# A change to a kernel

A Trainium2 kernel in raw Bass. Each change is traced through the code before it is run; then its result is given, and at the end why.

## The inputs

The reference program's inputs, by name, type and shape:

~~~text
x: float32 [12500, 32]
src: int32 [200000]
dst: int32 [200000]
edge_attr3_2x32: float32 [200000, 2, 32]
L0_gnn_W_l_in: float32 [64, 32]
L0_gnn_b_l_in: float32 [64]
L0_gnn_W_r_in: float32 [64, 32]
L0_gnn_W_l_out: float32 [32, 64]
L0_gnn_b_l_out: float32 [32]
L0_gnn_W_r_out: float32 [32, 64]
L1_gnn_W1: float32 [32, 32]
L1_gnn_b1: float32 [32]
L1_gnn_W2s: float32 [32, 64]
L1_gnn_b2s: float32 [64]
L1_gnn_W2d: float32 [32, 64]
L1_gnn_b2d: float32 [64]
L1_gnn_attn: float32 [1, 2, 32]
~~~

## The kernel

This version passes the check below. Parts that the changes do not touch are left out, as marked.

~~~python
import concourse.bass as bass
from concourse import mybir
from concourse.alu_op_type import AluOpType as ALU
from contextlib import ExitStack
F32 = mybir.dt.float32
I32 = mybir.dt.int32
BF16 = mybir.dt.bfloat16
F16 = mybir.dt.float16
ACT = mybir.ActivationFunctionType
AX = mybir.AxisListType
DVE_ENGINE = [mybir.EngineType.DVE]
SP_ENGINE = [mybir.EngineType.SP]
P = 128
# ... lines 14 to 17 left out
SLOTS = 4
SG = 2
ST = SG * K
IG = SLOTS * SG
F = 32
HID = 64
H = 2
ROW = HID + H
PART = 7
BEFORE = 3
SROWS = 64
BIG = 1.0e38
EPS = 1e-5
# ... lines 31 to 41 stand in the diff
        tile = 0
        for span, tiles, per_block, per_bank in CLASSES:
            for _ in range(tiles // per_block):
                block, first = len(self.blocks), len(self.units)
                banks, step = [], 2 if span == per_bank else 1
                for t in range(tile, tile + per_block, step):
                    item = len(self.items)
                    self.items.append({"tiles": list(range(t, t + step)), "span": span, "first": None})
# ... lines 50 to 52 left out
                for u in range(len(banks) // 2):
                    pair = banks[2 * u:2 * u + 2]
                    for item, _, _ in pair:
                        if self.items[item]["first"] is None:
                            self.items[item]["first"] = len(self.units)
                        self.items[item]["last"] = len(self.units)
                    self.units.append({"banks": pair, "block": block, "column": 2 * u * per_bank,
                                       "per_bank": per_bank})
# ... lines 61 to 83 stand in the diff
                n += 1
        assert n == count
        return at
# ... lines 87 to 89 left out
    rows = groups // K
# ... lines 91 to 96 left out
class Link:
    def __init__(self, engine, sem):
        self.engine, self.sem, self.count, self.base = engine, sem, 0, 0
    def __call__(self, instruction):
        instruction.then_inc(self.sem, 1)
        self.count += 1
        self.engine.wait_ge(self.sem, self.base + self.count)
    def iteration(self, i, per_iteration, before):
        self.base, self.count = i * per_iteration + before, 0
    def after(self, total):
# ... lines 107 to 109 left out
def build(nc, x, src, dst, edge_attr, wl_in, bl_in, wr_in, wl_out, bl_out, wr_out,
          w1, b1, w2s, b2s, w2d, b2d, attn, out):
    N, E = x.shape[0], src.shape[0]
    IT, G, J, NCH = sizes(N, E)
    LONG = K * GROUP
    NK = NCH * K
    FULLJ, RESTJ = E // LONG, E % LONG
    assert J <= P and RESTJ % K == 0 and N % K == 0
    y_dram = nc.dram_tensor("y_scratch", (NCH * GROUP, F), F32, kind="Internal").ap()
# ... lines 119 to 126 left out
    def skewed(engine, chunks, lags, step, unroll=2, peel=0):
# ... lines 128 to 137 left out
    with ExitStack() as whole:
        def sb(name, shape, dt=F32, ctx=whole):
            return ctx.enter_context(nc.sbuf_tensor(name, shape, dt))
        by_slot = {stage: [whole.enter_context(nc.semaphore(f"{stage}_gathered{s}")) for s in range(SLOTS)]
                   for stage in ("sum_x", "sum_y", "scores")}
        alone = {stage: whole.enter_context(nc.semaphore(f"{stage}_gathered"))
                 for stage in ("all_x", "all_y", "scores", "messages")}
        spent = []
        def new_sem(ctx, name):
            sem = ctx.enter_context(nc.semaphore(name))
            spent.append(sem.num)
            return sem
# ... lines 150 to 152 left out
                def _(dve):
                    dve.sem_clear(range(min(spent), max(spent) + 1))
            spent.clear()
        ident = sb("ident", [P, P])
# ... lines 157 to 161 left out
        w_out_t = sb("w_out_t", [HID, HID])
# ... lines 163 to 165 left out
        scratch = sb("scratch", [P, 16400])
# ... lines 167 to 172 left out
        head = Head()
        HB, T1 = len(head.blocks), HEAD_TILES
        JH = -(-T1 // 16)
# ... lines 176 to 181 stand in the diff
        head_key, at = scratch[:, at:at + HT], at + HT
        head_low, at = scratch[:, at:at + HT], at + HT
        count_up, at = scratch[:, at:at + WIDEST * NK // 2].bitcast(F16), at + WIDEST * NK // 2
        sums, at = scratch[:, at:at + 2 * F].rearrange("p (w f) -> p w f", w=2), at + 2 * F
        places, at = scratch[:, at:at + 2 * WINDOW].rearrange("p (w q) -> p w q", w=2), at + 2 * WINDOW
        lows, at = scratch[:, at:at + RING * P].bitcast(BF16).rearrange("p (i w q) -> p i w q", i=RING, w=2), at + RING * P
        assert at <= 16400
        flat_rest = rest[:, :, :, :].rearrange("p c k f -> p (c k) f")
# ... lines 190 to 194 left out
        flat_nodes = nodes[:, :, :, :].rearrange("p c k f -> p (c k) f")
        with ExitStack() as ctx:
# ... lines 197 to 206 left out
            w_rows = sb("w_rows", [HID, 4, HID], F32, ctx)
# ... lines 208 to 214 left out
            lowest = sb("lowest", [P, 1], F32, ctx)
            bad = sb("bad", [P, 5], F32, ctx)
            steps = scratch[:, 3 * LONG:4 * LONG]
# ... lines 218 to 224 stand in the diff
            start_row, limit_row = spare[0:1, 0:HT], spare[0:1, HT:2 * HT]
            of_class = lambda at: spare[0:1, at:at + len(CLASSES) * P].rearrange("a (c q) -> a c q", q=P)
            within_f = of_class(2 * HT)
            within_i, spread_i = (scratch[0:rows, at:at + len(CLASSES) * P].bitcast(I32)
# ... lines 229 to 258 left out
            turned = new_sem(ctx, "turned")
            turned_used = new_sem(ctx, "turned_used")
            w_turned = new_sem(ctx, "w_turned")
# ... lines 262 to 268 left out
            def _(pool):
# ... lines 270 to 277 left out
                pool.iota(count_i, [[1, WIDEST * NK]], base=0, channel_multiplier=0).then_inc(within_made, 1)
# ... lines 279 to 281 left out
                for i, (span, _, per_block, _) in enumerate(CLASSES):
                    pool.iota(spread_i[:, i, 0:per_block * span].rearrange("p (t d) -> p t d", d=span),
                              [[1, per_block], [0, span]], base=0, channel_multiplier=-1).then_inc(within_made, 1)
# ... lines 285 to 321 left out
            def _(act):
# ... lines 323 to 340 left out
                for span, tiles, per_block, _ in CLASSES:
                    blocks = tiles // per_block
# ... lines 343 to 349 left out
            def _(dve):
                link = Link(dve, link_sem)
                last = min(96, FULLJ // 32 * 32)
# ... lines 353 to 366 left out
                dve.wait_ge(turned, 1)
# ... lines 368 to 370 left out
                dve.wait_ge(turned, 2)
# ... lines 372 to 394 left out
                for span, tiles, per_block, _ in CLASSES:
                    blocks = tiles // per_block
# ... lines 397 to 414 left out
                dve.wait_ge(within_made, 3 + 2 * len(CLASSES))
                dve.tensor_copy(count_up, count_i)
                dve.tensor_scalar(spread_f, spread_i, 0, None, ALU.is_equal)
                dve.wait_ge(columns_loaded, len(CLASSES) * 16)
# ... lines 419 to 421 left out
                link(dve.tensor_copy(within[:, :], ps_w[:, 0, 0:len(CLASSES)]))
                link(dve.tensor_copy(head_rel[:, :], ps_w[:, 1, 0:HB]))
                b = 0
# ... lines 425 to 431 stand in the diff
                dve.memset(mark[:, :], 1.0).then_inc(head_placed, 1)
                dve.wait_ge(win_spread, 1)
# ... lines 434 to 470 left out
                for first in (0, ROW):
                    link(dve.tensor_tensor(linear[:, :], w_node[:, first:first + HID], attn_whole[0:F + 1, :], ALU.mult))
                    link(dve.tensor_scalar(linear[:, :], linear[:, :], SLOPE, None, ALU.mult))
                    link(dve.tensor_reduce(w_node[:, first + HID:first + ROW],
                                           linear[:, :].rearrange("p (h f) -> p h f", h=H), AX.X, ALU.add))
# ... lines 476 to 483 stand in the diff
                for which in range(2):
                    if which:
# ... lines 486 to 490 left out
                    t.then_inc(turned, 1)
# ... lines 492 to 506 left out
                pe.matmul(ps_s[:, 1, 0:T1 - 512], ones[0:1, :], limit_row[0:1, 512:T1], start=True, stop=True)\
                  .then_inc(limits_spread, 1)
                pe.wait_ge(within_ready, 1)
                for i in range(len(CLASSES)):
# ... lines 511 to 517 stand in the diff
                pe.matmul(ps_w[:, 1, 0:HB], ones[0:1, :], head_win_f[0:1, :], start=True, stop=True)\
                  .then_inc(head_spread, 1)
                pe.wait_ge(head_placed, 1)
# ... lines 521 to 536 stand in the diff
                cells = ring[:, 0:RING * WIDEST * NK].rearrange("p (i q) -> p i q", i=RING)
                ps_c = [ctx.enter_context(nc.psum_tensor(f"{tag}_ps_c{i}", [P, 2, 512], F32)) for i in range(2)]
                ps_d = ctx.enter_context(nc.psum_tensor(f"{tag}_ps_d", [P, 512], F32))
                ps_w = ctx.enter_context(nc.psum_tensor(f"{tag}_ps_w", [2 * F, 512], F32))
# ... lines 541 to 550 stand in the diff
                    for i in range(slots):
                        s = i % SLOTS
                        if i >= SLOTS:
                            pool.wait_ge(summed, i - SLOTS + 1)
                        pool.sem_inc(opened, 1)
                        for t in range(ST):
                            g, k = (n0 + i) * SG + t // K, t % K
                            pool.indirect_dma_start(
# ... lines 559 to 569 stand in the diff
                            part = u // 4
                            act.activation(parts[:, :, part * F:(part + 1) * F], carry, ACT.Copy).then_inc(cut, 1)
                        c, odd = divmod(u - TURN, 2)
                        if values is not None and 0 <= c < NCH and not odd:
                            act.wait_ge(turned, c + 1)
                            act.activation(table_a[F:2 * F, c * GROUP:(c + 1) * GROUP]
                                           .rearrange("f (p k) -> f k p", k=K),
                                           ps_w[F:2 * F, :].rearrange("f (k p) -> f k p", k=K), ACT.Copy)\
# ... lines 578 to 583 stand in the diff
                        act.activation(
                            counts[:, b % 2, :, unit["column"]:unit["column"] + 2 * q]
                            .rearrange("p a (h d) -> p h a d", h=2),
                            ps_c[u % 2][:, :, 0:q * NK].rearrange("p h (d a) -> p h a d", a=NK),
# ... lines 588 to 602 stand in the diff
                        if values is not None and 0 <= c < NCH and not odd:
                            if c:
                                pe.wait_ge(placed, c)
                            for k in range(K):
# ... lines 607 to 625 stand in the diff
                                pe.wait_ge(head_added, b)
                            pe.matmul(ps_w[0:F, 0:WINDOW], sums[0:columns, b % 2, :], places[0:columns, b % 2, :],
                                      start=True, stop=True).then_inc(windowed, 1)
                        for i in taken.get(step, ()):
                            pe.wait_ge(onehot_ready, i + 1)
                            if i >= 2:
                                pe.wait_ge(tail_added, (i - 1) * SG)
# ... lines 633 to 637 left out
                            m.then_inc(summed, 1)
                @block.vector
                def _(dve):
                    def make_onehot(i):
                        if i >= 2:
                            dve.wait_ge(summed, i - 1)
                        dve.tensor_tensor(
                            onehot[:, i % 2, :, :], wide(iota[:, :], 1, [P, ST, WINDOW]),
                            wide(dst_rel[:, (n0 + i) * SG:(n0 + i + 1) * SG, :].rearrange("p g k -> p (g k)"), 2,
# ... lines 647 to 654 stand in the diff
                                              head_key[:, tile:tile + 1], None, ALU.is_equal)
# ... lines 656 to 668 stand in the diff
                            dve.wait_ge(cut, step // 4 + 1)
# ... lines 670 to 685 stand in the diff
                            dve.wait_ge(windowed, b + 1)
                            if tail:
                                dve.wait_ge(tail_added, tail)
                            if b:
                                dve.wait_ge(head_added, b)
                            to = table_a[0:F, bass.ds(first, WINDOW)]
                            dve.tensor_tensor(to, to, ps_w[0:F, 0:WINDOW], ALU.add).then_inc(head_added, 1)
                            added = b + 1
                        for i in taken.get(step, ()):
                            if i + 1 < slots:
                                make_onehot(i + 1)
                            if i % SLOTS == 0:
                                last = min(G, (n0 + i + SLOTS) * SG)
# ... lines 699 to 701 left out
                            dve.wait_ge(summed, i + 1)
                            for g in range(SG):
                                if tail:
                                    dve.wait_ge(tail_added, tail)
                                if added:
                                    dve.wait_ge(head_added, added)
                                to = table_a[0:F, bass.ds(starts[i % SLOTS * SG + g], WINDOW)]
                                dve.tensor_tensor(to, to, ps_g[i % 2][:, g, :], ALU.add).then_inc(tail_added, 1)
# ... lines 710 to 717 left out
        def done(engine, instruction, sem, count):
            instruction.then_inc(sem, 1)
            engine.wait_ge(sem, count)
        def general_sum(tag, rows, table, slots, fill):
            with ExitStack() as ctx:
                rel = sb(f"{tag}_rel", [P, ST], F32, ctx)
                ps = ctx.enter_context(nc.psum_tensor(f"{tag}_ps", [rows, WINDOW], F32))
                sem = lambda n: new_sem(ctx, f"{tag}_{n}")
                zeroed, begun, dst_in, asked, onehot_ready, summed, added, stepped = map(sem, (
# ... lines 727 to 736 left out
                def _(sp):
                    def body(n, left):
                        sp.wait_ge(asked, n + 1)
                        sp.dma_start(rel[:, :], dcol_dram[:, bass.ds(n * ST, ST)]).then_inc(dst_in, 16)
                        programs["sync"](sp, n, left)
                    over(sp, body)
                @block.gpsimd
                def _(pool):
                    def body(n, left):
                        programs["gpsimd"](pool, n)
                    over(pool, body)
                @block.scalar
                def _(act):
                    def body(n, left):
                        programs["scalar"](act, n)
                    if "scalar" in programs:
                        over(act, body)
                @block.tensor
                def _(pe):
                    def body(n, left):
                        pe.wait_ge(programs["filled"], (n + 1) * programs["signals"])
                        pe.sem_inc(begun, 1)
                        with pe.Fori(0, NB) as b:
                            pe.wait_ge(onehot_ready, n * NB + b + 1)
                            for t in range(ST):
                                m = pe.matmul(ps[:, :], gath[:, 0, t, 0:rows], onehot[:, 0, t, :],
                                              start=(t == 0), stop=(t == ST - 1))
                            m.then_inc(summed, 1)
                    over(pe, body)
# ... lines 766 to 812 left out
                def _(sp):
                    with only_if_general(sp):
                        with sp.Fori(0, NS) as n:
                            sp.wait_ge(asked, n + 1)
                            sp.dma_start(near[:, :], dcol_dram[:, bass.ds(n * ST, ST)]).then_inc(dst_in, 16)
                        sp.wait_ge(scored, 1)
                        sp.dma_start(e_dram.rearrange("(g p k) h -> p g (k h)", p=P, k=K),
                                     general_e.rearrange("p g k h -> p g (k h)")).then_inc(stored, 16)
                        sp.wait_ge(stored, 16)
                @block.gpsimd
                def _(pool):
                    with only_if_general(pool):
                        with pool.Fori(0, NS) as n:
                            pool.wait_ge(indices, n + 1)
                            pool.sem_inc(opened, 1)
                            for end, table in enumerate((fs_dram, fd_dram)):
                                for t in range(ST):
                                    pool.indirect_dma_start(
                                        out=gath[:, end, t, 0:table.shape[1]], out_offset=None, in_=table,
                                        in_offset=bass.IndirectOffsetOnAxis(ap=idx_buf[:, end, t:t + 1], axis=0),
                                    ).then_inc(gathered, 16)
# ... lines 834 to 855 left out
        def general_softmax():
            with ExitStack() as ctx:
# ... lines 858 to 872 left out
                def _(sp):
                    with only_if_general(sp):
                        for s in passes:
                            with sp.Fori(0, J) as q:
                                sp.wait_ge(s["asked"], q + 1)
                                sp.dma_start(scratch[:, 0:H * LONG],
                                             e_dram.rearrange("(j q) h -> j (q h)", q=LONG)[bass.ds(q, 1), :]
                                             .to_broadcast([P, H * LONG])).then_inc(s["rows_in"], 16)
                                sp.dma_start(dst_all, drow_dram[bass.ds(q, 1), :].to_broadcast([P, LONG]))\
                                  .then_inc(s["rows_in"], 16)
                        sp.wait_ge(stats_ready, 1)
                        sp.dma_start(nd_dram.rearrange("(b p) c -> p b c", p=P), stats[:, :, :]).then_inc(stored, 16)
                        sp.wait_ge(stored, 16)
                @block.scalar
                def _(act):
                    with only_if_general(act):
                        s = passes[1]
                        with act.Fori(0, J) as q:
                            with act.Fori(0, NB) as b:
                                act.wait_ge(s["centred"], q * NB + b + 1)
                                act.activation(val, val, ACT.Exp).then_inc(s["exp"], 1)
                @block.gpsimd
                def _(pool):
                    with only_if_general(pool):
                        pool.iota(idx_buf[:, 0, 0:1], [[0, 1]], base=0, channel_multiplier=1).then_inc(number_in, 1)
                @block.vector
                def _(dve):
                    link = Link(dve, link_sem)
                    with only_if_general(dve):
# ... lines 902 to 905 left out
                        for which, s in enumerate(passes):
                            with dve.Fori(0, J) as q:
# ... lines 908 to 911 left out
                                with dve.Fori(0, NB) as b:
# ... lines 913 to 918 left out
                                    sums = stats[:, bass.ds(b, 1), H:2 * H].rearrange("p b h -> p (b h)")
# ... lines 920 to 923 left out
                                    op, kept = (ALU.add, sums) if which else (ALU.max, tops)
                                    done(dve, dve.tensor_reduce(found[:, :], val, AX.X, op), s["found"], step)
                                    done(dve, dve.tensor_tensor(kept, kept, found[:, :], op), s["kept"], step)
                                    done(dve, dve.tensor_scalar(number[:, :], number[:, :], float(P), None, ALU.add),
                                         s["stepped"], step)
                        sums = stats[:, :, H:2 * H]
# ... lines 930 to 932 left out
        def messages():
            gathered = alone["messages"]
            def fill(ctx, asked):
                near = sb("general_near", [P, ST], F32, ctx)
                exps = sb("general_exps", [P, ST, H], F32, ctx)
                weight = sb("general_weight", [P, ST, H], F32, ctx)
                sem = lambda n: new_sem(ctx, f"gm_{n}")
                near_in, indices, opened, filled, r_in, link_sem, less, exp_done, centred, msg_exp = map(sem, (
# ... lines 941 to 945 left out
                def on_sync(sp, n, left):
                    sp.dma_start(near[:, :], dcol_dram[:, bass.ds(n * ST, ST)]).then_inc(near_in, 16)
                    for g in range(SG):
                        parts = min(P, max(0, left - g * GROUP) // K)
# ... lines 950 to 969 left out
                def on_vector(dve, n):
# ... lines 971 to 990 left out
                    dve.tensor_tensor(heads(en), heads(en), over(weight[:, :, :]), ALU.mult).then_inc(centred, 1)
                    dve.wait_ge(msg_exp, n + 1)
                    link(dve.tensor_reduce(weight[:, :, :], heads(en), AX.X, ALU.add))
                    link(dve.reciprocal(weight[:, :, :], weight[:, :, :]))
                    dve.tensor_tensor(heads(en), heads(en), over(weight[:, :, :]), ALU.mult).then_inc(filled, 1)
                return {"vector": on_vector, "gpsimd": on_gpsimd, "sync": on_sync, "scalar": on_scalar,
                        "filled": filled, "signals": 1}
# ... lines 998 to 1004 stand in the diff
            y_sb, left = (scratch[:, i * NK * F:(i + 1) * NK * F].rearrange("p (a f) -> p a f", f=F) for i in range(2))
            hid = scratch[0:HID, at:at + 2 * GROUP].rearrange("p (w k q) -> p w k q", w=2, k=K)
            ps_h = [ctx.enter_context(nc.psum_tensor(f"ps_h{i}", [HID, K, P], F32)) for i in range(2)]
            ps_y = [ctx.enter_context(nc.psum_tensor(f"ps_y{i}", [P, K, HID], F32)) for i in range(2)]
            sem = lambda n: new_sem(ctx, f"n0_{n}")
            h_summed, h_ready, y_summed, y_used, y_stored, cut, less = map(
                sem, ("h_summed", "h_ready", "y_summed", "y_used", "y_stored", "cut", "less"))
# ... lines 1012 to 1054 left out
            def _(dve):
                def take_off(g, part):
                    rows = spans[g]
                    dve.wait_ge(cut, g * 3 + part + 1)
                    dve.tensor_tensor(left[:, rows, :], (left if part else y_sb)[:, rows, :],
                                      parts[:, rows, part * F:(part + 1) * F], ALU.subtract).then_inc(less, 1)
# ... lines 1061 to 1071 left out
            def _(pool):
                for c in range(NCH):
                    pool.wait_ge(h_summed, c + 1)
                    pool.memset(table_a[0:F, c * GROUP:(c + 1) * GROUP], 0.0)
            @block.sync
            def _(sp):
                for g in range(len(spans)):
                    sp.wait_ge(y_used, (g + 1) * SPAN)
                    sp.dma_start(y_dram[g * SPAN * GROUP:(g + 1) * SPAN * GROUP, :]
# ... lines 1081 to 1087 stand in the diff
        def layer_norm(dve, act_sqrt, sqrt_done, link, v, work, mean, var, result):
            link(dve.tensor_reduce(mean[:, :], v, AX.X, ALU.add))
# ... lines 1090 to 1097 left out
        with ExitStack() as ctx:
# ... lines 1099 to 1105 left out
            sem = lambda n: new_sem(ctx, f"n1_{n}")
            (staged, bias_loaded, turned, link_sem, var_ready, sqrt_done, x1_ready, x_turned, x_copied, f_summed,
             f_copied, r_copied) = map(sem, (
                "staged", "bias_loaded", "turned", "link", "var_ready", "sqrt_done", "x1_ready", "x_turned",
                "x_copied", "f_summed", "f_copied", "r_copied"))
            stored = [sem(f"stored{i}") for i in range(2)]
            flat_rest = rest[:, :, :, :].rearrange("p c k f -> p (c k) f")
            with ExitStack() as part:
# ... lines 1114 to 1116 left out
                def _(sp):
                    sp.dma_start(bl_out_b[:, :], bl_out.rearrange("(a f) -> a f", a=1).to_broadcast([P, F]))\
                      .then_inc(bias_loaded, 16)
                    sp.wait_ge(bias_loaded, 16)
                @block.tensor
                def _(pe):
                    for c in range(NCH):
                        for k in range(K):
                            t = pe.transpose(ps[:, c * K + k, :], table_a[0:F, c * GROUP + k:(c + 1) * GROUP:K],
                                             ident[0:F, 0:F])
                    t.then_inc(turned, 1)
                @block.scalar
                def _(act):
                    act.wait_ge(var_ready, 1)
                    act.activation(var[:, :], var[:, :], ACT.Sqrt).then_inc(sqrt_done, 1)
                @block.vector
                def _(dve):
                    link = Link(dve, link_sem)
                    link(dve.tensor_tensor(flat_nodes, flat_nodes, flat_rest, ALU.add))
                    dve.wait_ge(bias_loaded, 16)
                    link(dve.tensor_tensor(flat_nodes, flat_nodes, wide(bl_out_b[:, :], 1, [P, NK, F]), ALU.add))
                    dve.wait_ge(turned, 1)
                    link(dve.tensor_tensor(flat_nodes, flat_nodes, ps[:, :, :], ALU.add))
                    layer_norm(dve, var_ready, sqrt_done, link, flat_nodes, work, mean, var, flat_nodes)
                    dve.memset(xt[F:F + 1, :, :, :], 1.0)
# ... lines 1142 to 1197 left out
            def _(pool):
                pool.memset(table_a[0:HID, :], 0.0)
                pool.memset(e_tab[:, :, :, :], 0.0)
            @block.sync
            def _(sp):
                def step(c, par, lo, hi):
                    if inside(NCH, lo, hi, 0):
                        sp.wait_ge(f_copied, c + 1)
                        for which, table in enumerate((fs_dram, fd_dram)):
                            sp.dma_start(table[bass.ds(c * GROUP, GROUP), :].rearrange("(p k) f -> p (k f)", k=K),
                                         fsd[:, par, which, :, :].rearrange("p k f -> p (k f)")).then_inc(stored[par], 16)
                skewed(sp, NCH, 0, step)
                sp.wait_ge(stored[0], (NCH + 1) // 2 * 32)
                sp.wait_ge(stored[1], NCH // 2 * 32)
# ... lines 1212 to 1243 left out
            weight = sb("weight", [P, SLOTS, ST * H], F32, ctx)
            bias = sb("bias", [P, SLOTS, ST * H], F32, ctx)
            total = sb("total", [P, SLOTS, ST * H], F32, ctx)
            ends = sb("ends", [P, 4], F32, ctx)
# ... lines 1248 to 1256 left out
            def sem(n):
                return new_sem(ctx, f"e_{n}")
# ... lines 1259 to 1261 left out
            onehot_ready, opened = sem("onehot_ready"), sem("opened")
# ... lines 1263 to 1271 left out
             added) = map(sem, ("multiplied", "top_ready", "bias_ready", "exp_done", "sum_ready", "rec_ready",
                                "msg_ready", "oh_msg_ready", "summed", "added"))
# ... lines 1274 to 1729 left out
        with ExitStack() as ctx:
# ... lines 1731 to 1742 left out
            def _(pe):
                for g, rows in enumerate(spans):
                    if g >= 4:
                        pe.wait_ge(taken_in, g - 3)
                    for i, a in enumerate(range(rows.start, rows.stop)):
                        c, k = divmod(a, K)
                        to = ps[g % 4 * 2 + i // 16][:, i % 16 * F:(i % 16 + 1) * F]
                        m = pe.matmul(to, table_a[0:HID, c * GROUP + k:(c + 1) * GROUP:K], w1_twice[:, :], start=True,
                                      stop=True)
                    m.then_inc(projected, 1)
            @block.scalar
            def _(act):
                for g, rows in enumerate(spans):
                    act.wait_ge(var_ready, g + 1)
                    act.activation(var[:, rows], var[:, rows], ACT.Sqrt).then_inc(sqrt_done, 1)
            @block.vector
            def _(dve):
                link = Link(dve, link_sem)
                def centre(g, rows):
                    v, m = flat_rest[:, rows, :], mean[:, rows]
                    dve.wait_ge(projected, g + 1)
                    for half, lo, hi in ((0, 0, 16), (1, 16, SPAN * K)):
                        part = flat_rest[:, rows.start + lo:rows.start + hi, :]
                        added = dve.tensor_tensor(part, part, ps[g % 4 * 2 + half][:, 0:(hi - lo) * F]
# ... lines 1767 to 1786 left out
            def _(sp):
                full, sent = N // GROUP, 0
                for g in range(len(spans)):
                    lo, hi = g * SPAN, min((g + 1) * SPAN, full)
                    sp.wait_ge(out_ready, g + 1)
                    sp.dma_start(out[lo * GROUP:hi * GROUP, :].rearrange("(c p k) f -> p c (k f)", p=P, k=K),
                                 nodes[:, lo:hi, :, :].rearrange("p c k f -> p c (k f)")).then_inc(stored, 16)
                    sent += 16
                left = (N - full * GROUP) // K
                sp.dma_start(out[full * GROUP:N, :].rearrange("(p k) f -> p (k f)", k=K),
                             nodes[0:left, full, :, :].rearrange("p k f -> p (k f)")).then_inc(stored, 16)
                sp.wait_ge(stored, sent + 16)
# ... lines 1799 to 1801 left out
def kernel(**inputs):
# ... lines 1803 to 1807 left out
    for name in _INS:
        a = np.ascontiguousarray(inputs[name])
        arrays[f"in_{name}"] = a
        args.append(nc.dram_tensor(f"in_{name}", a.shape, mybir.dt.from_np(a.dtype), kind="ExternalInput").ap())
# ... lines 1812 to 1814 left out
~~~

## The check

Each version is built for the chip and then run in the instruction-level simulator with its race detector on. The run must end, and the outputs must be finite and agree with the reference within bounds. A version can fail by a data race, a semaphore race, a deadlock, NaN or inf, wrong values, a read of memory that it has not written, or a refusal by the build. The simulator fills memory that was never written with NaN and refuses most reads of bytes that still belong to an earlier tile.

## Change 1, to the kernel above

~~~diff
--- before.py
+++ after.py
@@ -31,11 +31,13 @@
 SLOPE = 0.2
 CLAMPED = "set-up clamps the starts"
 NOWHERE = 1 << 20
-CLASSES = ((4, 224, 32, 4), (8, 288, 16, 4), (12, 280, 10, 4), (16, 56, 8, 4))
+CLASSES = ((4, 224, 32, 4), (8, 288, 16, 4), (12, 280, 10, 4), (16, 184, 8, 4))
+FIRST_TILES = 848
 HEAD_TILES = sum(tiles for _, tiles, _, _ in CLASSES)
 WIDEST = max(span for span, _, _, _ in CLASSES)
 RING = 4
 LEAD = 2
+QUARTERS = 4
 class Head:
     def __init__(self):
         self.blocks, self.units, self.items = [], [], []
@@ -61,23 +63,40 @@
                 self.blocks.append({"tile": tile, "tiles": per_block, "span": span, "columns": per_block * span,
                                     "first": first, "end": len(self.units)})
                 tile += per_block
-        self.steps = len(self.units) + 8
-        self.products, self.parts_at, self.window_at, self.add_at = {}, {}, {}, {}
-        for b, block in enumerate(self.blocks):
-            after = block["end"]
-            if b + 1 < len(self.blocks):
-                length = self.blocks[b + 1]["end"] - after - 2
+        self.first_blocks = sum(block["tile"] < FIRST_TILES for block in self.blocks)
+class Plan:
+    def __init__(self, head, read, blocks):
+        self.read, self.blocks = read, head.blocks[:blocks]
+        self.first_unit = head.blocks[read]["first"]
+        self.first_item = head.units[self.first_unit]["banks"][0][0]
+        self.end_unit = head.blocks[blocks - 1]["end"]
+        self.end_item = head.units[self.end_unit - 1]["banks"][1][0] + 1
+        self.products, self.parts_at, self.window_at, self.add_at, self.unit_at = {}, {}, {}, {}, {}
+        self.weight = [2350.0] * (QUARTERS * read)
+        for b in range(read):
+            for i in range(QUARTERS):
+                self.products.setdefault(b * QUARTERS + i, []).append((b, i, QUARTERS))
+            self.ends(b, (b + 1) * QUARTERS)
+        for u in range(self.first_unit, self.end_unit):
+            self.unit_at[len(self.weight)] = u
+            self.weight.append(900.0)
+        for b in range(read, blocks):
+            after = QUARTERS * read + head.blocks[b]["end"] - self.first_unit
+            if b + 1 < blocks:
+                length = head.blocks[b + 1]["end"] - head.blocks[b]["end"] - 2
             else:
                 length = 4
             for i in range(length):
                 self.products.setdefault(after + i, []).append((b, i, length))
-            self.parts_at.setdefault(after + length + 1, []).append(b)
-            self.window_at.setdefault(after + length + 2, []).append(b)
-            self.add_at.setdefault(after + length + 3, []).append(b)
+            self.ends(b, after + length + 1)
+        self.steps = len(self.weight) + 8
+    def ends(self, b, after):
+        self.parts_at.setdefault(after, []).append(b)
+        self.window_at.setdefault(after + 1, []).append(b)
+        self.add_at.setdefault(after + 2, []).append(b)
     def slots(self, count):
-        weight = [2 * unit["per_bank"] for unit in self.units]
-        whole, at, n, done = sum(weight), {}, 0, 0
-        for u, w in enumerate(weight):
+        whole, at, n, done = sum(self.weight), {}, 0, 0
+        for u, w in enumerate(self.weight):
             done += w
             while n < count and done * (count + 1.5) >= whole * (n + 1.5):
                 at.setdefault(u, []).append(n)
@@ -176,6 +195,7 @@
         assert T1 % ST == 0 and NK * 5 <= 512
         HT = JH * 16
         COUNTS = NK * P
+        count_dram = nc.dram_tensor("count_scratch", (head.first_blocks, P, NK * P), BF16, kind="Internal").ap()
         head_win = sb("head_win", [1, HB], I32)
         head_rel = sb("head_rel", [P, HB])
         at = COUNTS
@@ -218,7 +238,7 @@
             reach = scratch[:, 4 * LONG:4 * LONG + G * K]
             bad_row = sb("bad_row", [1, P], F32, ctx)
             ps_t = ctx.enter_context(nc.psum_tensor("ps_t", [P, 16, P], F32))
-            ps_w = ctx.enter_context(nc.psum_tensor("ps_w", [P, 8, 64], F32))
+            ps_w = ctx.enter_context(nc.psum_tensor("ps_w", [P, 4, 128], F32))
             ps_b = ctx.enter_context(nc.psum_tensor("ps_b", [P, 512], F32))
             ps_s = ctx.enter_context(nc.psum_tensor("ps_starts", [P, 2, 512], F32))
             spare = e_tab[:, :, :, :].rearrange("p g k h -> p (g k h)")[:, len(CLASSES) * P:]
@@ -425,7 +445,7 @@
                 for i, (span, tiles, per_block, _) in enumerate(CLASSES):
                     blocks = tiles // per_block
                     columns = head_rel[0:per_block * span, b:b + blocks]
-                    dve.scalar_tensor_tensor(columns, ps_w[0:per_block * span, 6, b:b + blocks],
+                    dve.scalar_tensor_tensor(columns, ps_w[0:per_block * span, 3, b:b + blocks],
                                              within[0:per_block * span, i:i + 1],
                                              columns, ALU.add, ALU.subtract)
                     b += blocks
@@ -476,8 +496,8 @@
                 dve.wait_ge(w_turned, 1)
                 dve.tensor_copy(w_in_t[0:F, :], ps_w[0:F, 2, 0:HID])
                 dve.tensor_copy(w_in_t[F:2 * F, :], ps_w[F:2 * F, 2, 0:HID])
-                dve.tensor_copy(w_out_t[:, 0:F], ps_w[0:HID, 4, 0:F])
-                dve.tensor_copy(w_out_t[:, F:HID], ps_w[0:HID, 5, 0:F])
+                dve.tensor_copy(w_out_t[:, 0:F], ps_w[0:HID, 2, HID:HID + F])
+                dve.tensor_copy(w_out_t[:, F:HID], ps_w[0:HID, 2, HID + F:2 * HID])
             @block.tensor
             def _(pe):
                 pe.wait_ge(rows_ready, 1)
@@ -511,7 +531,7 @@
                     pe.transpose(ps_w[:, 0, i:i + 1], within_f[0:1, i, :], ident[0:1, 0:1])
                 b = 0
                 for i, (span, tiles, per_block, _) in enumerate(CLASSES):
-                    pe.matmul(ps_w[0:per_block * span, 6, b:b + tiles // per_block],
+                    pe.matmul(ps_w[0:per_block * span, 3, b:b + tiles // per_block],
                               spread_f[0:per_block, i, 0:per_block * span],
                               column_f[0:per_block, b:b + tiles // per_block], start=True, stop=True)
                     b += tiles // per_block
@@ -521,16 +541,20 @@
                 pe.wait_ge(w_loaded, 15 * 16)
                 pe.transpose(ps_w[0:F, 2, 0:HID], w_rows[0:HID, 0, 0:F], ident[0:HID, 0:HID])
                 pe.matmul(ps_w[F:2 * F, 2, 0:HID], w_rows[0:HID, 1, 0:F], ident[0:HID, 0:HID], start=True, stop=True)
-                pe.transpose(ps_w[0:HID, 4, 0:F], w_rows[0:F, 2, :], ident[0:F, 0:F])
-                pe.transpose(ps_w[0:HID, 5, 0:F], w_rows[0:F, 3, :], ident[0:F, 0:F]).then_inc(w_turned, 1)
+                pe.transpose(ps_w[0:HID, 2, HID:HID + F], w_rows[0:F, 2, :], ident[0:F, 0:F])
+                pe.transpose(ps_w[0:HID, 2, HID + F:2 * HID], w_rows[0:F, 3, :], ident[0:F, 0:F]).then_inc(w_turned, 1)
                 pe.wait_ge(win_ready, 1)
                 pe.matmul(ps_b[:, 0:G], ones[0:1, :], win_f[0:1, :], start=True, stop=True).then_inc(win_spread, 1)
                 pe.wait_ge(bad_ready, 1)
                 pe.transpose(ps_b[0:1, 0:P], bad[:, 3:4], ident[:, :]).then_inc(bad_turned, 1)
         TURN = 150
-        def segment_sum_pass(tag, table_dram, values, carry):
-            n0, slots = T1 // ST, IT * SLOTS - T1 // ST
-            taken = head.slots(slots)
+        def segment_sum_pass(tag, table_dram, values, carry, plan, store):
+            done = plan.blocks[-1]["tile"] + plan.blocks[-1]["tiles"]
+            n0, slots = done // ST, IT * SLOTS - done // ST
+            taken = plan.slots(slots)
+            read = plan.read
+            def kept_before(b):
+                return head.blocks[b]["end"] - plan.first_unit
             with ExitStack() as ctx:
                 counts = scratch[:, 0:COUNTS].bitcast(BF16).rearrange("p (w a q) -> p w a q", w=2, a=NK)
                 ring = e_tab[:, :, :, :].rearrange("p g k h -> p (g k h)").bitcast(BF16)
@@ -541,10 +565,15 @@
                 ps_g = [ctx.enter_context(nc.psum_tensor(f"{tag}_ps_g{i}", [F, K, WINDOW], F32)) for i in range(2)]
                 sem = lambda n: new_sem(ctx, f"{tag}_{n}")
                 gathered = by_slot[tag]
+                def product_of(b):
+                    return ps_c[1][:, 1, 0:3 * F] if b < read and b % 2 else ps_d[:, 0:3 * F]
                 opened, padded, cells_made, counted, kept, cut, less, multiplied, summed_up, windowed, \
-                    head_added, onehot_ready, summed, tail_added, turned, placed = map(sem, (
+                    head_added, onehot_ready, summed, tail_added, turned, placed, quarter_used = map(sem, (
                         "opened", "padded", "cells_made", "counted", "kept", "cut", "less", "multiplied",
-                        "summed_up", "windowed", "head_added", "onehot_ready", "summed", "tail_added", "turned", "placed"))
+                        "summed_up", "windowed", "head_added", "onehot_ready", "summed", "tail_added", "turned", "placed",
+                        "quarter_used"))
+                stored = [sem(f"stored{w}") for w in range(2)]
+                loaded = [sem(f"loaded{q}") for q in range(2 * QUARTERS)]
                 block = ctx.enter_context(nc.Block())
                 @block.gpsimd
                 def _(pool):
@@ -559,11 +588,29 @@
                                 out=gath[:, s, t, 0:F], out_offset=None, in_=table_dram,
                                 in_offset=bass.IndirectOffsetOnAxis(ap=src_idx[:, g, k:k + 1], axis=0),
                             ).then_inc(gathered[s], 16)
+                @block.sync
+                def _(sp):
+                    for b in range(len(plan.blocks) if store else 0):
+                        sp.wait_ge(kept, kept_before(b))
+                        sp.dma_start(count_dram[b, :, :], counts[:, b % 2, :, :].rearrange("p a q -> p (a q)"))\
+                          .then_inc(stored[b % 2], 16)
+                    for w in range(2 if store else 0):
+                        sp.wait_ge(stored[w], (len(plan.blocks) + 1 - w) // 2 * 16)
+                    for b in range(read):
+                        for i in range(QUARTERS):
+                            if b >= 2 and i == QUARTERS - 1:
+                                sp.wait_ge(multiplied, b - 1)
+                            elif b >= 2:
+                                sp.wait_ge(quarter_used, (b - 2) * (QUARTERS - 1) + i + 1)
+                            rows = slice(NK * i // QUARTERS, NK * (i + 1) // QUARTERS)
+                            sp.dma_start(counts[:, b % 2, rows, :].rearrange("p a q -> p (a q)"),
+                                         count_dram[b, :, rows.start * P:rows.stop * P])\
+                              .then_inc(loaded[b % 2 * QUARTERS + i], 16)
                 @block.scalar
                 def _(act):
                     if values is not None:
                         act.activation(parts[:, :, 0:F], values, ACT.Copy).then_inc(cut, 1)
-                    for u, unit in enumerate(head.units):
+                    for u, unit in enumerate(head.units[plan.first_unit:plan.end_unit]):
                         b, q = unit["block"], unit["per_bank"]
                         if values is not None and u in (4, 8):
                             act.wait_ge(less, u // 4)
@@ -578,6 +625,8 @@
                                .then_inc(placed, 1)
                         if b >= 2:
                             act.wait_ge(multiplied, b - 1)
+                            if store:
+                                act.wait_ge(stored[b % 2], b // 2 * 16)
                         else:
                             act.wait_ge(padded, 1)
                         act.wait_ge(counted, u + 1)
@@ -588,15 +637,18 @@
                             ACT.Copy).then_inc(kept, 1)
                 @block.tensor
                 def _(pe):
-                    for step in range(head.steps):
-                        if step < len(head.units):
-                            unit = head.units[step]
+                    for step in range(plan.steps):
+                        if step in plan.unit_at:
+                            unit = head.units[plan.unit_at[step]]
+                            u = plan.unit_at[step] - plan.first_unit
                             q = unit["per_bank"]
-                            pe.wait_ge(cells_made, unit["banks"][1][0] + 1)
-                            if step >= 2:
-                                pe.wait_ge(kept, step - 1)
+                            pe.wait_ge(cells_made, unit["banks"][1][0] + 1 - plan.first_item)
+                            if u >= 2:
+                                pe.wait_ge(kept, u - 1)
+                            elif read:
+                                pe.wait_ge(summed_up, read - 1)
                             for h, (item, i, at) in enumerate(unit["banks"]):
-                                m = pe.matmul(ps_c[step % 2][:, h, 0:q * NK], lows[:, item % RING, i, :],
+                                m = pe.matmul(ps_c[u % 2][:, h, 0:q * NK], lows[:, item % RING, i, :],
                                               cells[:, item % RING, at * NK:(at + q) * NK], start=True, stop=True)
                             m.then_inc(counted, 1)
                         c, odd = divmod(step - TURN + 2, 2)
@@ -607,19 +659,26 @@
                                 m = pe.matmul(ps_w[F:2 * F, k * P:(k + 1) * P], values[:, c * K + k, :], ident[:, :],
                                               start=True, stop=True)
                             m.then_inc(turned, 1)
-                        for b, i, length in head.products.get(step, ()):
+                        for b, i, length in plan.products.get(step, ()):
                             if i == 0:
-                                pe.wait_ge(kept, head.blocks[b]["end"])
+                                if b >= read:
+                                    pe.wait_ge(kept, kept_before(b))
                                 if values is not None:
                                     pe.wait_ge(cut, 3)
-                                if b >= 1:
+                                if b > read:
                                     pe.wait_ge(summed_up, b)
+                                elif b >= 2:
+                                    pe.wait_ge(summed_up, b - 1)
+                            if b < read:
+                                pe.wait_ge(loaded[b % 2 * QUARTERS + i], b // 2 * 16 + 16)
                             for a in range(NK * i // length, NK * (i + 1) // length):
-                                m = pe.matmul(ps_d[:, 0:3 * F], counts[:, b % 2, a, :], parts[:, a, :],
+                                m = pe.matmul(product_of(b), counts[:, b % 2, a, :], parts[:, a, :],
                                               start=(a == 0), stop=(a == NK - 1))
                             if i == length - 1:
                                 m.then_inc(multiplied, 1)
-                        for b in head.window_at.get(step, ()):
+                            elif b < read:
+                                m.then_inc(quarter_used, 1)
+                        for b in plan.window_at.get(step, ()):
                             columns = head.blocks[b]["columns"]
                             pe.wait_ge(summed_up, b + 1)
                             if b >= 1:
@@ -647,8 +706,8 @@
                                  [P, ST, WINDOW]), ALU.is_equal).then_inc(onehot_ready, 1)
                     def make_cells(n):
                         item = head.items[n]
-                        if n >= RING:
-                            dve.wait_ge(counted, head.items[n - RING]["last"] + 1)
+                        if n - RING >= plan.first_item:
+                            dve.wait_ge(counted, head.items[n - RING]["last"] + 1 - plan.first_unit)
                         for i, tile in enumerate(item["tiles"]):
                             width = item["span"] * NK
                             dve.tensor_scalar(cells[:, n % RING, i * width:(i + 1) * width], count_up[:, 0:width],
@@ -656,13 +715,15 @@
                             d = dve.tensor_scalar(lows[:, n % RING, i, :], count_up[:, 0:P],
                                                   head_low[:, tile:tile + 1], None, ALU.is_equal)
                         d.then_inc(cells_made, 1)
-                    unused = scratch[:, 0:COUNTS].rearrange("p (c q) -> p c q", q=P // 2)
-                    dve.memset(unused[:, :, 60:], 0.0).then_inc(padded, 1)
-                    made, starts = 0, []
+                    if not read:
+                        unused = scratch[:, 0:COUNTS].rearrange("p (c q) -> p c q", q=P // 2)
+                        dve.memset(unused[:, :, 60:], 0.0).then_inc(padded, 1)
+                    made, starts = plan.first_item, []
                     added, tail = 0, 0
                     make_onehot(0)
-                    for step in range(head.steps):
-                        while made < len(head.items) and head.items[made]["first"] <= step + LEAD:
+                    for step in range(plan.steps):
+                        while made < plan.end_item and head.items[made]["first"] <= (
+                                step + LEAD - read * QUARTERS + plan.first_unit):
                             make_cells(made)
                             made += 1
                         if values is not None and step in (1, 5):
@@ -670,16 +731,16 @@
                             part = step // 4
                             dve.tensor_tensor(carry, values if part == 0 else carry,
                                               parts[:, :, part * F:(part + 1) * F], ALU.subtract).then_inc(less, 1)
-                        for b in head.parts_at.get(step, ()):
+                        for b in plan.parts_at.get(step, ()):
                             dve.wait_ge(multiplied, b + 1)
                             if b >= 2:
                                 dve.wait_ge(windowed, b - 1)
                             columns = head.blocks[b]["columns"]
                             dve.tensor_scalar(places[0:columns, b % 2, :], iota[0:columns, :],
                                               head_rel[0:columns, b:b + 1], None, ALU.is_equal)
-                            dve.tensor_reduce(sums[0:columns, b % 2, :], ps_d[0:columns, 0:3 * F]
+                            dve.tensor_reduce(sums[0:columns, b % 2, :], product_of(b)[0:columns, :]
                                               .rearrange("p (w f) -> p f w", w=3), AX.X, ALU.add).then_inc(summed_up, 1)
-                        for b in head.add_at.get(step, ()):
+                        for b in plan.add_at.get(step, ()):
                             first = nc.values_load_multi_w_load_instructions(
                                 head_win[0:1, b:b + 1], engines=DVE_ENGINE, min_val=0, max_val=N,
                                 skip_runtime_bounds_check_because=CLAMPED)[1][0]
@@ -998,7 +1059,7 @@
             return fill
         early = whole.enter_context(ExitStack())
         parts = sb("parts", [P, NK, 3 * F], BF16, early)
-        segment_sum_pass("sum_x", x, flat_nodes, flat_rest)
+        segment_sum_pass("sum_x", x, flat_nodes, flat_rest, Plan(head, 0, head.first_blocks), True)
         general_sum("all_x", F, table_a, E, gathering("all_x", x, F))
         with ExitStack() as ctx:
             at = 2 * NK * F
@@ -1081,7 +1142,7 @@
                                  .rearrange("(c p k) f -> p c (k f)", p=P, k=K),
                                  y_sb[:, spans[g], :].rearrange("p (c k) f -> p c (k f)", k=K)).then_inc(y_stored, 16)
                 sp.wait_ge(y_stored, 16 * len(spans))
-        segment_sum_pass("sum_y", y_dram, None, None)
+        segment_sum_pass("sum_y", y_dram, None, None, Plan(head, head.first_blocks, HB), False)
         general_sum("all_y", F, table_a, E, gathering("all_y", y_dram, F))
         early.close()
         reset_semaphores()
~~~

### Trace

1. Inventory, in diff order.
- `CLASSES`: the last class grows from 56 to 184 tiles; `FIRST_TILES = 848` and `QUARTERS = 4` are new.
- `Head` loses its schedule. `Plan` builds it for `read` reloaded blocks followed by blocks to be counted.
- `count_dram`: DRAM, [first_blocks, P, NK*P], bf16.
- Set-up `ps_w`: [P, 8, 64] becomes [P, 4, 128]; slots 4, 5, 6 move to slot 2 and slot 3.
- `segment_sum_pass`: takes plan/store; adds `product_of` (`ps_d` or `ps_c[1][:, 1]`) and semaphores `quarter_used`, `stored[2]`, `loaded[8]`.
- New SP program: stores and reloads `counts`.
- ACT: waits on `stored`. PE: relative unit numbers, new `summed_up` and `loaded` waits. DVE: relative cells, conditional padding, reduce from `product_of`.
- Calls: sum_x counts and stores the first blocks; sum_y reloads them and counts the rest.

2. Sizes. Blocks are 224/32 = 7, 288/16 = 18, 280/10 = 28, 184/8 = 23, so HB = 76 and HEAD_TILES = 976. Blocks starting below tile 848 number 7+18+28+7 = 60, so `first_blocks` = 60. A unit covers 2 banks of 4 columns, so a 16-span block has 16 units. Sum_y therefore has 240 quarter steps, then 256 units at steps 240 to 495.

3. Set-up PSUM. Would 76 columns fit? The old 64-wide slot would not hold them; 128 does, and 4*128 fp32 is 2 KiB, the same single bank. Slot 2 holds columns 0:64, 64:96 and 96:128, which are disjoint. Each write there starts its own group and nothing accumulates across them, so the bit clearing that the Trainium skill's PSUM page gives to a first matmul costs nothing. `T1 - 512` = 464 fits a bank. HT rises by 128 columns, unless the class sum differs, to 976; the scratch total is held by `assert at <= 16400`, and the `e_tab` width cannot be formed here.

4. Sum_x stores. Can ACT overwrite a window still being stored? SP waits `kept >= kept_before(b)` and raises `stored[b % 2]`. ACT for b = 2 waits `stored[0] >= 16`, for b = 31 `stored[1] >= 240`, for b = 59 `stored[1] >= 464`. Each equals the stores of all earlier blocks of that parity, one in flight per semaphore. SP's last waits are 480 and 480, 30 blocks each. This suspicion closes on `act.wait_ge(stored[b % 2], b // 2 * 16)`.

5. Are stored bytes all written? The 120-column blocks leave bf16 columns 120 to 127 alone, but the memset and earlier 128-column blocks wrote them. ACT waits on `padded` before its first `kept`, so SP is ordered behind the memset too.

6. Reloads in sum_y. Blocks 0 and 1 load without waits into windows that no other instruction of the pass has touched. Block 2, quarter 0 waits `quarter_used >= 1`; quarter 2 waits 3; quarter 3 waits `multiplied >= 1`. Block 59 waits 172, 173, 174 and `multiplied >= 58`. PE raises `quarter_used` three times per block and `multiplied` once, so these match. PE waits `loaded[b % 2 * 4 + i]` for `b // 2 * 16 + 16`: 16 for b = 0, 480 for b = 59. A full 16 per DMA, one DMA in flight per semaphore, is what the DMA page asks for. The four row ranges cover 0 to NK.

7. Handover of `counts`. ACT for block 60 waits `multiplied >= 59`, so block 58 has been consumed; block 61 waits 60. No conflict with the loads, since PE waited on those.

8. Product banks. Even reloaded blocks use `ps_d`, odd ones `ps_c[1][:, 1, 0:3 * F]`. PE on block b waits `summed_up >= b - 1`, which covers block b-2 in the same bank. Block 60 returns to `ps_d` and waits 59, covering block 58; block 61 waits 61. Sound among products.

9. Do the counting units respect the bank lent to products? Unit u writes `ps_c[u % 2][:, h, 0:q * NK]` for h = 0, 1. Unit 1 at step 241 writes `ps_c[1][:, 1]` from column 0. The last odd reloaded block is 59, and its product is in the same bank, columns 0:96. DVE reads it at `parts_at` step (59+1)*4 = 240 and then raises `summed_up` to 60. Units 0 and 1 execute `elif read: pe.wait_ge(summed_up, read - 1)`, which is 59. That covers blocks 0 to 58, not block 59.

10. Does another wait order unit 1 behind that reduce?
- `cells_made`: DVE makes items when `first <= step + LEAD - 240 + first_unit`. The item for unit 0 is made at step 238 and one first used in unit 1 at step 239 at the latest, both ahead of the reduce at step 240.
- `kept`: only for u >= 2.
- Window of block 59: `window_at` is 241, with `pe.wait_ge(summed_up, b + 1)` = 60, but it follows the unit's matmuls within step 241.
- Products at step 240: block 60 starts at 240+16 = 256, so none.
- A slot taken at step 240 waits for `onehot_ready` from the previous slot's turn and `tail_added` of the slot before that. Total weight spread over the slots puts turns several steps apart, so neither reaches past DVE's step 240 reduce; none carries `summed_up` 60.

11. So PE's unit 1 write and DVE's `tensor_reduce` of `product_of(59)` are unordered. PE needs only block 58's sums, already done around step 236, while DVE must wait for `multiplied` 60 and do a `tensor_scalar` first. The PSUM page calls a TensorE write with a VectorE access of one bank and quadrant a collision, and here even the bytes overlap. Product 59 could also be overwritten before it is summed.

12. Remaining places. `kept_before`, `counted` and `make_cells` all subtract `first_unit` or `first_item` consistently. Unused `padded` is never awaited in sum_y because b >= 60. `slots` places every slot by step 495, since done equals whole there. PSUM stays at 4+1+1+2 banks if each `ps_g` is one bank.

13. Weighing. No cyclic wait and no unwritten read was found, and the stores and reloads are closed. The unordered pair on `ps_c[1][:, 1]` between block 59's reduce and unit 1 is present on every schedule as a missing order; wrong sums would only be its consequence. The forecast is a data race in the sum_y pass.

Verdict before the run: it fails with a data race (chance of passing: 6 in 100).

### Result

The version failed with a data race.

~~~text
PsumBankConflict: PSUM bank conflict (core 0): DVE READ(sum_y_ps_c1) and the earlier PE WRITE(sum_y_ps_c1) both use PSUM bank 3, partitions 0-31, and nothing orders them: the earlier instruction is PE instruction #15439 and engine DVE is only synchronized with PE instructions through #15435.
Prior Instruction I-34083 :  PE Matmult out=[dt.float32@sum_y_ps_c1_set+512:[[1024, 128], [1, 400]]] in=[dt.bfloat16@e_tab_set+1200:[[7344, 128], [1, 400]], dt.bfloat16@scratch_set+31744:[[32800, 128], [1, 128]]] start_tensor_calc=True stop_tensor_calc=True tile_size=(128, 128) tile_position=(0, 0)  update:S[sum_y_counted]++1
Current Instruction I-39042 : DVE TensorReduce out=[dt.float32@scratch_set+15584:[[16400, 128], [1, 32]]] in=[dt.float32@sum_y_ps_c1_set+512:[[1024, 128], [1, 32], [32, 3]]] op=AluOpType.add axis=AxisListType.X  update:S[sum_y_summed_up]++1
~~~

## Trying a fix

Steps 9 to 11 found this. I-34083 is unit 1's matmul at ps_c1 offset 512, with 400 columns. I-39042 is block 59's reduce of columns 0:96 there, unordered because `pe.wait_ge(summed_up, read - 1)` asks for 59. Unit 1 needs 60.

~~~diff
--- before.py
+++ after.py
@@ -647,5 +647,5 @@
                                 pe.wait_ge(kept, u - 1)
                             elif read:
-                                pe.wait_ge(summed_up, read - 1)
+                                pe.wait_ge(summed_up, read - 1 + u)
                             for h, (item, i, at) in enumerate(unit["banks"]):
                                 m = pe.matmul(ps_c[u % 2][:, h, 0:q * NK], lows[:, item % RING, i, :],
~~~

Unit 0 writes `ps_c[0]`, which is never lent, and still waits for 59. Unit 1 now waits for 60, raised by the reduce that reads its bank. The new risk is a cycle, but that reduce needs `multiplied` 60 and `windowed` 58, both issued by PE before step 241, and the cells DVE makes up to step 240 reuse no ring slot of this pass. A fault in a left-out part could still have been hidden. Chance of passing: 88 in 100.

The patched version passed the check.

The run confirms that asking unit 1 for `summed_up` 60 cures the fault without a deadlock; the patched version was not run on a chip. It gives up the overlap of unit 1's matmuls with block 59's reduce and keeps the whole change. Unit 0's wait for 59 stays although no product uses `ps_c[0]`.

## Why change 1 failed

The rule is that a PE write must be ordered against every ScalarE or VectorE access to the same PSUM bank and 32-partition quadrant. Here the DVE read of product 59 must come before unit 1's write. Before the change `ps_c` held only counts, guarded by `kept`, and products used `ps_d`, guarded by `summed_up`. A chip could give wrong sums: the Trainium skill's PSUM page says that such accesses, meeting in time, raise `PSUM_COLLISION` and mostly give the reader wrong data. Product 59 could also be overwritten unsummed.

The trace in hindsight. The forecast was right, by the right cause. Steps 9 and 11 decided it and hold. The totals that bear on it also hold when recounted: 60 reloaded blocks, 240 quarter steps and 256 units.

Step 10's remark that slot turns lie "several steps apart" rested on a guess, because the slot count is not printed. The result settles that doubt: nothing ordered the pair. Step 12's bank total is conditional on `ps_g` being one bank each. Steps 4 to 8 named no fault, and the patched version keeps those lines.

To carry over. When a change lends a PSUM bank to another producer, take the last borrower's index and check that the first write to that bank after the handover is ordered after that borrower's reader, by its own wait or through another. A wait that is one count short leaves that last read uncovered.
